# A change to a kernel

A Trainium2 kernel in raw Bass for eight cores. Each change is traced through the code before it is run; then its result is given, and at the end why.

## The reference

~~~python
import numpy as np
import jax
import jax.numpy as jnp
def _softmax(x, axis=-1):
    return jax.nn.softmax(x, axis=axis)
def _gelu(x):
    return jax.nn.gelu(x, approximate=True)
def _silu(x):
    return jax.nn.silu(x)
def _sigmoid(x):
    return jax.nn.sigmoid(x)
def _layernorm(x, axis=-1, eps=1e-5):
    m = jnp.mean(x, axis=axis, keepdims=True)
    v = jnp.var(x, axis=axis, keepdims=True)
    return (x - m) / jnp.sqrt(v + eps)
def _scatter_add(tgt, idx, src, axis=0):
    return tgt.at[idx].add(src)
def _segment_sum(src, seg, n):
    return jax.ops.segment_sum(src, seg, n)
kernel_name = 'mk_seq_preln_d1_jaxref_2048_46e308'
def setup_inputs(seed: int = 0):
    np.random.seed(seed)
    _w = jnp.asarray
    def _L0_attn_setup():
        import jax, jax.numpy as jnp
        import numpy as np
        from jax import lax
        B, N, D = (4, 4096, 2048)
        E = 128
        H = D // E
        CHUNK = 64
        EPS = 1e-06
        def rmsnorm(x, w):
            var = jnp.mean(jnp.square(x), axis=-1, keepdims=True)
            return x * lax.rsqrt(var + EPS) * w
        def chunked_gla(q, v, log_f):
            b, n, h, e = q.shape
            nc = n // CHUNK
            k = 1.0 - jnp.exp(log_f)
            def to_chunks(t):
                return t.reshape(b, nc, CHUNK, h, e).transpose(1, 0, 2, 3, 4)
            qs, ks_, vs, lfs = map(to_chunks, (q, k, v, log_f))
            A = jnp.cumsum(lfs, axis=2)
            mask = jnp.tril(jnp.ones((CHUNK, CHUNK), dtype=bool))
            def step(S, xs):
                qc, kc, vc, Ac = xs
                q_dec = qc * jnp.exp(Ac)
                k_dec = kc * jnp.exp(-Ac)
                scores = jnp.einsum('bthe,bshe->bhts', q_dec, k_dec)
                scores = jnp.where(mask[None, None], scores, 0.0)
                o_intra = jnp.einsum('bhts,bshe->bthe', scores, vc)
                o_inter = jnp.einsum('bthe,bhef->bthf', q_dec, S)
                A_last = Ac[:, -1]
                k_rem = kc * jnp.exp(A_last[:, None] - Ac)
                S_new = jnp.exp(A_last)[..., None] * S + jnp.einsum('bthe,bthf->bhef', k_rem, vc)
                return (S_new, o_intra + o_inter)
            S0 = jnp.zeros((b, h, e, e), dtype=q.dtype)
            _, o = lax.scan(step, S0, (qs, ks_, vs, A))
            return o.transpose(1, 0, 2, 3, 4).reshape(b, n, h, e)
        key = jax.random.key(seed)
        ks = jax.random.split(key, 6)
        std = 0.02
        x = jax.random.normal(ks[0], (B, N, D), dtype=jnp.float32)
        Wq = jax.random.normal(ks[1], (D, D), dtype=jnp.float32) * std
        Wk = jax.random.normal(ks[2], (D, D), dtype=jnp.float32) * std
        Wv = jax.random.normal(ks[3], (D, D), dtype=jnp.float32) * std
        Wo = jax.random.normal(ks[4], (D, D), dtype=jnp.float32) * std
        norm_w = jnp.ones((D,), dtype=jnp.float32)
        return {'x': x, 'Wq': Wq, 'Wk': Wk, 'Wv': Wv, 'Wo': Wo, 'norm_w': norm_w}
    _L0_attn_in = _L0_attn_setup()
    def _L0_ffn_setup():
        import jax, jax.numpy as jnp
        import numpy as np
        B, S, DIM = (2, 2048, 2048)
        INTER = 1024
        E = 8
        K = 2
        N_SHARED = 1
        ROUTE_SCALE = 1.0
        key = jax.random.key(seed)
        ks = jax.random.split(key, 8)
        s_in = 1.0 / np.sqrt(DIM)
        s_hid = 1.0 / np.sqrt(INTER)
        return {'x': jax.random.normal(ks[0], (B, S, DIM), dtype=jnp.float32), 'gate_w': jax.random.normal(ks[1], (E, DIM), dtype=jnp.float32) * s_in, 'w1': jax.random.normal(ks[2], (E, INTER, DIM), dtype=jnp.float32) * s_in, 'w2': jax.random.normal(ks[3], (E, DIM, INTER), dtype=jnp.float32) * s_hid, 'w3': jax.random.normal(ks[4], (E, INTER, DIM), dtype=jnp.float32) * s_in, 'ws1': jax.random.normal(ks[5], (N_SHARED * INTER, DIM), dtype=jnp.float32) * s_in, 'ws2': jax.random.normal(ks[6], (DIM, N_SHARED * INTER), dtype=jnp.float32) * s_hid, 'ws3': jax.random.normal(ks[7], (N_SHARED * INTER, DIM), dtype=jnp.float32) * s_in}
    _L0_ffn_in = _L0_ffn_setup()
    _d = {
        "L0_attn_x": _L0_attn_in["x"],
        "L0_attn_Wq": _L0_attn_in["Wq"],
        "L0_attn_Wk": _L0_attn_in["Wk"],
        "L0_attn_Wv": _L0_attn_in["Wv"],
        "L0_attn_Wo": _L0_attn_in["Wo"],
        "L0_attn_norm_w": _L0_attn_in["norm_w"],
        "L0_ffn_gate_w": _L0_ffn_in["gate_w"],
        "L0_ffn_w1": _L0_ffn_in["w1"],
        "L0_ffn_w2": _L0_ffn_in["w2"],
        "L0_ffn_w3": _L0_ffn_in["w3"],
        "L0_ffn_ws1": _L0_ffn_in["ws1"],
        "L0_ffn_ws2": _L0_ffn_in["ws2"],
        "L0_ffn_ws3": _L0_ffn_in["ws3"],
    }
    _x0 = _d["L0_attn_x"]
    _d["L0_attn_x"] = jax.random.normal(jax.random.fold_in(jax.random.key(seed), 1), (4, 4096, 2048), dtype=_x0.dtype)
    del _x0
    return _d
def reference(L0_attn_x, L0_attn_Wq, L0_attn_Wk, L0_attn_Wv, L0_attn_Wo, L0_attn_norm_w, L0_ffn_gate_w, L0_ffn_w1, L0_ffn_w2, L0_ffn_w3, L0_ffn_ws1, L0_ffn_ws2, L0_ffn_ws3):
    def _L0_attn_ref(x, Wq, Wk, Wv, Wo, norm_w):
        import jax, jax.numpy as jnp
        import numpy as np
        from jax import lax
        B, N, D = (4, 4096, 2048)
        E = 128
        H = D // E
        CHUNK = 64
        EPS = 1e-06
        def rmsnorm(x, w):
            var = jnp.mean(jnp.square(x), axis=-1, keepdims=True)
            return x * lax.rsqrt(var + EPS) * w
        def chunked_gla(q, v, log_f):
            b, n, h, e = q.shape
            nc = n // CHUNK
            k = 1.0 - jnp.exp(log_f)
            def to_chunks(t):
                return t.reshape(b, nc, CHUNK, h, e).transpose(1, 0, 2, 3, 4)
            qs, ks_, vs, lfs = map(to_chunks, (q, k, v, log_f))
            A = jnp.cumsum(lfs, axis=2)
            mask = jnp.tril(jnp.ones((CHUNK, CHUNK), dtype=bool))
            def step(S, xs):
                qc, kc, vc, Ac = xs
                q_dec = qc * jnp.exp(Ac)
                k_dec = kc * jnp.exp(-Ac)
                scores = jnp.einsum('bthe,bshe->bhts', q_dec, k_dec)
                scores = jnp.where(mask[None, None], scores, 0.0)
                o_intra = jnp.einsum('bhts,bshe->bthe', scores, vc)
                o_inter = jnp.einsum('bthe,bhef->bthf', q_dec, S)
                A_last = Ac[:, -1]
                k_rem = kc * jnp.exp(A_last[:, None] - Ac)
                S_new = jnp.exp(A_last)[..., None] * S + jnp.einsum('bthe,bthf->bhef', k_rem, vc)
                return (S_new, o_intra + o_inter)
            S0 = jnp.zeros((b, h, e, e), dtype=q.dtype)
            _, o = lax.scan(step, S0, (qs, ks_, vs, A))
            return o.transpose(1, 0, 2, 3, 4).reshape(b, n, h, e)
        b, n, d = x.shape
        q = jax.nn.silu(x @ Wq.T)
        f = jax.nn.sigmoid(x @ Wk.T)
        log_f = jax.nn.log_sigmoid(f)
        v = x @ Wv.T
        q, v, log_f = (t.reshape(b, n, H, E) for t in (q, v, log_f))
        o = chunked_gla(q, v, log_f)
        o = o.reshape(b, n, d)
        o = rmsnorm(o, norm_w)
        return o @ Wo.T
    def _L0_ffn_ref(x, gate_w, w1, w2, w3, ws1, ws2, ws3):
        import jax, jax.numpy as jnp
        import numpy as np
        B, S, DIM = (2, 2048, 2048)
        INTER = 1024
        E = 8
        K = 2
        N_SHARED = 1
        ROUTE_SCALE = 1.0
        shape = x.shape
        xf = x.reshape(-1, DIM)
        scores = jax.nn.softmax(xf @ gate_w.T, axis=-1)
        weights, idx = jax.lax.top_k(scores, K)
        weights = weights * ROUTE_SCALE
        h = jnp.einsum('td,eid->eti', xf, w1)
        g = jax.nn.silu(h) * jnp.einsum('td,eid->eti', xf, w3)
        eo = jnp.einsum('eti,edi->etd', g, w2)
        comb = jnp.einsum('tke,tk->te', jax.nn.one_hot(idx, E, dtype=xf.dtype), weights)
        y = jnp.einsum('etd,te->td', eo, comb)
        z = jax.nn.silu(xf @ ws1.T) * (xf @ ws3.T) @ ws2.T
        return (y + z).reshape(shape)
    x = L0_attn_x
    x = x + _L0_attn_ref(_layernorm(x, axis=-1), L0_attn_Wq, L0_attn_Wk, L0_attn_Wv, L0_attn_Wo, L0_attn_norm_w)
    x = x + _L0_ffn_ref(_layernorm(x, axis=-1), L0_ffn_gate_w, L0_ffn_w1, L0_ffn_w2, L0_ffn_w3, L0_ffn_ws1, L0_ffn_ws2, L0_ffn_ws3)
    return x
~~~

## The kernel

This version passes the check below. Parts that the changes do not touch are left out, as marked.

~~~python
from collections import deque
import numpy as np
import concourse.bass as bass
import concourse.mybir as mybir
from concourse.bass_utils import run_bass_kernel_spmd
from concourse.alu_op_type import AluOpType as OP
F32 = mybir.dt.float32
BF16 = mybir.dt.bfloat16
I32 = mybir.dt.int32
U32 = mybir.dt.uint32
AF = mybir.ActivationFunctionType
AX = mybir.AxisListType
D = 2048
H = 16
TOK = 2048
PRE = 384
CAP = 640
NX = 8
SLOTS = NX * CAP
EPS_LN = 1e-5
EPS_RMS = 4e-6
FAR = 65536.0
SMALL = 2.0 ** -32
BACK = 2.0 ** 64
SB0 = 16512
BLOCKS = [(8, 8, [(0, 512), (512, 512)])]
BLOCKS += [(e, CAP // 128, [(0, 256), (256, CAP - 256)]) for e in range(NX)]
BLOCKS += [(8, 8, [(0, 512), (512, 512)])]
NB = len(BLOCKS)
# ... lines 30 to 45 stand in the diff
AUSE = [ABUF[:_a].count(ABUF[_a]) for _a in range(24)]
MIXES = ((), (0,), (1, 2), (3,), (4, 5), (6,), (7, 8), (9,))
QH = [(0, 0), (1, 0), (0, 1), (1, 1), (0, 2), (1, 2), (2, 0), (2, 1), (2, 2), (3, 0), (3, 1), (3, 2),
      (4, 0), (4, 1), (0, 3), (4, 2)]
for _h in range(3, H):
    QH += [(1, _h), (2, _h), (3, _h)] + ([(0, _h + 1)] if _h + 1 < H else []) + [(4, _h)]
NG = len(QH)
SLOT = {qh: g for g, qh in enumerate(QH)}
NT = [4 if q else 3 for q, h in QH]
NS = [4 if q in (1, 2, 3) else 3 for q, h in QH]
ON, PH, TC = [], [], []
_at = {}
_on = _tc = 0
for _g, (_q, _h) in enumerate(QH):
    PH.append(_at.get(_h))
    TC.append(_tc)
    _tc += NS[_g]
    _on += 1 if _q else 0
    ON.append(_on)
    _at[_h] = _g
VAT = {0: [(0, 0, 0), (0, 0, 1)], 1: [(0, 1, 0), (0, 1, 1)], 2: [(1, 0, 0), (1, 0, 1)], 3: [(1, 1, 0), (1, 1, 1)],
       5: [(0, 2, 0), (0, 2, 1)], 6: [(1, 2, 0)], 7: [(1, 2, 1)], 8: [(0, 3, 0), (0, 3, 1)],
       9: [(1, 3, 0)], 10: [(1, 3, 1)], 11: [(0, 4, 0), (0, 4, 1)], 12: [(1, 4, 0)], 13: [(1, 4, 1)]}
_rest = [(j, b, a) for j in range(2, 8) for b in range(5) for a in range(2)]
for _g in range(15, NG):
# ... lines 71 to 74 left out
VN = {u: i for i, u in enumerate(VU)}
# ... lines 76 to 96 left out
for _i, _c in enumerate(COPIES):
    COPY_AT[COPY0 + _i * (SLOT[2, 15] - COPY0) // len(COPIES)].append(_c)
# ... lines 99 to 116 left out
class Kernel:
    def __init__(self):
# ... lines 119 to 139 left out
        at = lambda n, s, dt, o: nc.alloc_sbuf_tensor_at(n, s, dt, offset=SB0 + o)
# ... lines 141 to 148 left out
        self.v = [at("v%d" % i, [128, 19, 256], BF16, p) for i, p in enumerate((143360, 161280))]
        self.wv = [at("wv%d" % i, [128, 4096], BF16, p) for i, p in enumerate((153088, 122880))]
# ... lines 151 to 170 left out
        self.iden = at("iden", [128, 128], BF16, o)
# ... lines 172 to 179 left out
        self.G = at("G", [128, 2, 4], F32, o + 3488)
        self.ql = at("ql", [128, 2, 16], F32, o + 5088)
        self.st1 = at("st1", [128, 24], F32, o + 3584)
        self.st2 = at("st2", [128, 24], F32, o + 3712)
        self.mv2 = at("mv2", [128, 4], F32, o + 3808)
        self.lg = at("lg", [128, 8], F32, o + 3872)
        self.mx = at("mx", [128, 8], F32, o + 3904)
        self.ix = at("ix", [128, 8], U32, o + 3936)
        self.ex = at("ex", [128, 8], F32, o + 3968)
        self.rt = at("rt", [128, 16], F32, o + 4000)
        self.m12 = at("m12", [128, 2, 8], F32, o + 4064)
        self.mr = at("mr", [128, 2, 8], F32, o + 4128)
        self.sel = at("sel", [128, 8], BF16, o + 4192)
        self.cnt = at("cnt", [128, 8], F32, o + 4224)
        self.r8 = at("r8", [128, 8], F32, o + 4256)
        self.idx = at("idx", [128, 16, 2], I32, o + 4288)
        self.wts = at("wts", [128, 16, 2], F32, o + 4416)
        self.cov = at("cov", [128, 16, 8], F32, o + 4544)
        self.flag = at("flag", [128, 8], I32, o + 5056)
        self.Gs = at("Gs", [128, 2, 4], F32, o + 5216)
        self.wide = at("wide", [128, 8], I32, o + 5408)
        self.mvp = at("mvp", [128, NX1, 4], F32, o + 5440)
        self.rcol = at("rcol", [128, 32], F32, o + 5248)
        self.g0 = [at("g0_%d" % i, [128, 8, 512], BF16, p) for i, p in enumerate((114688, 122880))]
        self.xg = [at("xg%d" % i, [128, 16, CAP], BF16, 20480 * i) for i in range(2)]
# ... lines 205 to 210 stand in the diff
        gg = [at("gg%d" % i, [128, D], BF16, p)
              for i, p in enumerate((16384, 36864, 57344, 114688, 118784, 61440))]
        self.gg = [gg[0:2], gg[2:4], gg[4:6]]
        self.acc = [self.y1[0], self.y1[1]]
        self.acc += [at("acc%d" % (2 + i), [128, D], F32, p)
                     for i, p in enumerate((172032, 180224, 188416, 196608, 0, 8192, 40960, 49152))]
        ring = [163840, 167936] + [65536 + 4096 * i for i in range(12)] + [135168, 139264, 159744]
        self.wr = [at("wr%d" % i, [128, D], BF16, p) for i, p in enumerate(ring)]
        self.fx = at("fx", [128, 4, D], BF16, 0)
        self.f13 = [at("f13_%d" % i, [128, D], BF16, 16384 + 4096 * i) for i in range(2)]
        self.f2 = [at("f2_%d" % i, [128, D], BF16, 24576 + 4096 * i) for i in range(8)]
        self.fg = at("fg", [128, 8, 512], BF16, 57344)
        self.fs = at("fs", [128, 512], BF16, 65536)
        self.fo = at("fo", [128, D], F32, 66560)
        self.ps = nc.alloc_psum_tensor("ps", [128, 8, 512], F32)
        self.CONSTS = [0.25, -0.5, EPS_LN, EPS_RMS]
        for i, val in enumerate(self.CONSTS):
            nc.const_aps.register(F32, float(val), self.cst[:, i:i + 1])
        sem = nc.alloc_semaphore
        self.d_cst = sem("d_cst")
        self.d_xp = [sem("d_xp%d" % i) for i in range(NSTG)]
        self.d_wk = [sem("d_wk%d" % i) for i in range(3)]
        self.d_wq = [sem("d_wq%d" % i) for i in range(3)]
        self.d_wv = [[sem("d_wv%d_%d" % (i, j)) for j in range(2)] for i in range(2)]
# ... lines 235 to 243 left out
        self.d_eo = [sem("d_eo%d" % i) for i in range(2)]
# ... lines 245 to 247 left out
        self.d_wr = [sem("d_wr%d" % i) for i in range(NRING)]
# ... lines 249 to 301 left out
        self.t_y = sem("t_y")
# ... lines 303 to 307 left out
        self.a_eo = sem("a_eo")
        self.v_eo = sem("v_eo")
        self.v_z = sem("v_z")
        self.v_cmb = sem("v_cmb")
# ... lines 312 to 324 left out
        self.bank = {}
# ... lines 326 to 328 left out
    def halves(self, t, off, step, nt):
        return self.part(t, off, [[65, nt], [step, 2], [1, 64]])
    def groups(self, t, off, nt):
        return self.part(t, off, [[520, 2], [65, nt], [1, 64]])
    def tiles(self, t, nt):
        return self.part(t, 0, [[128, nt], [64, 2], [1, 64]])
    def pbf(self, b):
        return self.ps[:, b, :].bitcast(BF16)
    def take(self, t, key, freed):
        b, cond = self.banks.popleft()
        if cond:
            t.wait_ge(cond[0], cond[1])
        self.banks.append((b, freed))
        self.bank[key] = b
        return b
    def pe_ln(self, t, L):
        q, i = ln_tile(L)
        t.wait_ge(self.v_xn1, L + 1)
        for hf in range(2):
            b = self.take(t, ("ln", L, hf), (self.a_ln, 2 * L + hf + 1))
            for k in range(8):
                ins = t.transpose(self.pbf(b)[:, k * 128:(k + 1) * 128],
                                  self.xp[L % NSTG][:, (8 * hf + k) * 128:(8 * hf + k + 1) * 128],
                                  self.iden[:, :])
# ... lines 353 to 355 left out
    def pe_k(self, t, g):
# ... lines 357 to 360 left out
        b = self.take(t, ("k", g), (self.a_th1, g + 1))
# ... lines 362 to 376 left out
    def pe_v(self, t, u):
# ... lines 378 to 382 left out
        b = self.take(t, ("v", n), (self.a_v, n + 1))
# ... lines 384 to 395 left out
    def pe_wo(self, t, n, dg, f0=0, f1=16):
        if f0 == 0:
            t.wait_ge(self.a_sq, own(SLOT[n // 4 + 1, 15]))
            self.take(t, ("wo", n, dg), (self.v_y1, 4 * n + dg + 1))
        b = self.bank["wo", n, dg]
# ... lines 401 to 409 left out
    def pe_x2(self, t, n, take):
        t.wait_ge(self.v_xn2, n + 1)
        for hf in range(2):
            b = take(t, ("x2", n, hf), (self.a_x2, 2 * n + hf + 1))
            for k in range(8):
                ins = t.transpose(self.pbf(b)[:, k * 128:(k + 1) * 128],
                                  self.xn2[n % 3][:, (8 * hf + k) * 128:(8 * hf + k + 1) * 128],
                                  self.iden[:, :])
            ins.then_inc(self.t_x2, 1)
    def pe_gate(self, t, n, take):
        t.wait_ge(self.a_x2, 2 * n + 2)
        b = take(t, ("gate", n), (self.v_lg, n + 1))
# ... lines 422 to 425 left out
    def pe_rank(self, t, n, take):
        t.wait_ge(self.v_sel, n + 1)
        b = take(t, ("rank", n), (self.v_cnt, n + 1))
# ... lines 429 to 431 left out
    def pe_left(self, t, step, take):
        if step == 1:
            self.pe_gate(t, 14, take)
        elif step == 2:
            self.pe_x2(t, 15, take)
        elif step == 3:
            self.pe_rank(t, 14, take)
            self.pe_gate(t, 15, take)
        elif step == 6:
            self.pe_rank(t, 15, take)
# ... lines 442 to 451 left out
    def pe_kt(self, t, g):
        t.wait_ge(self.v_kd, g + 1)
        b = self.take(t, ("kT", g), (self.a_kT, g + 1))
        for i in range(NS[g]):
            ins = t.transpose(self.pbf(b)[:, i * 128:(i + 1) * 128],
                              self.kd[:, i * 128:(i + 1) * 128], self.iden[:, :])
# ... lines 458 to 489 left out
    def pe_program(self, t):
# ... lines 491 to 542 left out
        for n in range(16):
            for dg in range(4):
# ... lines 545 to 551 left out
                if dg == 0 and n >= 2:
                    self.pe_gate(t, n - 2, self.take)
                if dg == 3 and n >= 2:
                    self.pe_rank(t, n - 2, self.take)
                if dg == 3 and n >= 1:
                    self.pe_x2(t, n - 1, self.take)
# ... lines 558 to 560 left out
        with t.If(r > CAP):
            self.pe_general(t)
    def pe_xg(self, t, e):
        for j in range(5):
            n = 5 * e + j
            t.wait_ge(self.d_xst[j], 16 * (e + 1))
            for hf in range(2):
                b = self.take(t, ("xg", n, hf), (self.v_xg if hf else self.a_xg, n + 1))
                for k in range(8):
                    ins = t.transpose(self.pbf(b)[:, k * 128:(k + 1) * 128],
                                      self.xst[j][:, (8 * hf + k) * 128:(8 * hf + k + 1) * 128],
                                      self.iden[:, :])
            ins.then_inc(self.t_xg, 1)
    def pe_ffn(self, t):
        self.banks.appendleft((7, (self.a_rc, 2)))
        for b in range(NB):
            self.pe_hidden(t, b, BLOCKS[b][2])
            if b == 0:
                t.wait_ge(self.v_flag, 1)
                count = []
                one = t.to_reg(1)
                self.cols = [t.shape_register(e) for e in range(NX)]
                for e in range(NX):
                    width = t.value_load(self.wide[0:1, e:e + 1], min_val=NARROW, max_val=CAP - 256)
                    count.append(width)
                    t.move_shape([self.cols[e]], [[(one, width), (one, one), (one, one), (one, one)]])
            if b < NX:
                self.pe_xg(t, b)
            self.pe_down(t, b)
# ... lines 590 to 599 stand in the diff
            t.wait_ge(self.v_xg, 5 * b)
        for ic in range(8):
            for wh in range(2):
                c = 24 * b + 2 * ic + wh
                t.wait_ge(self.d_wr[c % NRING], 16 * (c // NRING + 1))
                for s, (off, w) in enumerate(splits):
                    n = HN[b, ic, s]
                    if b == 0 and ic == 0 and wh == 0:
                        t.wait_ge(self.a_x2, 8 * (s + 1))
                    if b == NB - 1 and ic == 0 and wh == 0:
                        t.wait_ge(self.d_s3x[s], 64)
                    bk = self.take(t, (wh, b, ic, s), (self.v_g, n) if wh else (self.a_sil, n))
                    if s and 0 < b < NB - 1:
                        self.pe_tail(t, b, c, wh, bk)
                        continue
                    for k in range(16):
                        if b == 0:
                            rhs = self.s0x[s][:, :, k * 128:(k + 1) * 128]
                        elif b < NB - 1:
                            rhs = self.xg[(b - 1) % 2][:, k, off:off + w]
                        else:
                            rhs = self.s3x[s][:, :, k * 128:(k + 1) * 128]
                        ins = t.matmul(self.ps[:, bk, 0:w], self.wr[c % NRING][:, k * 128:(k + 1) * 128], rhs,
                                       start=(k == 0), stop=(k == 15))
                    ins.then_inc(self.t_u3 if wh else self.t_h, 1)
            if b == 0 and ic < 3:
                for step in LATE[ic]:
                    self.pe_left(t, step, self.take)
    def pe_tail(self, t, b, c, wh, bk):
        cols = self.cols[b - 1]
        for k in range(16):
            ins = t.matmul(self.ps[:, bk, 0:CAP - 256].shape_from_register(cols),
                           self.wr[c % NRING][:, k * 128:(k + 1) * 128],
                           self.xg[(b - 1) % 2][:, k, 256:CAP].shape_from_register(cols),
                           start=(k == 0), stop=(k == 15))
        ins.then_inc(self.t_u3 if wh else self.t_h, 1)
    def pe_down(self, t, b):
        nt, splits = BLOCKS[b][1], BLOCKS[b][2]
        t.wait_ge(self.v_g, HN[b, 7, len(splits) - 1])
# ... lines 639 to 645 stand in the diff
        n = YN[b, tt, dg]
# ... lines 647 to 656 stand in the diff
            if 0 < b < NB - 1:
                lhs = self.gb[:, ic, tt * 128:(tt + 1) * 128]
            else:
                lhs = (self.g3 if b else self.g0)[tt // 4][:, ic, (tt % 4) * 128:(tt % 4 + 1) * 128]
# ... lines 661 to 676 stand in the diff
        n = 0
        for e in range(NX):
            for blk in range(4):
                u = 4 * e + blk
                t.wait_ge(self.f_x, 64 * (u + 1))
                for ic in range(8):
                    t.wait_ge(self.f_w13, 32 * (8 * u + ic + 1))
                    if 8 * u + ic:
                        t.wait_ge(self.f_gd, 8 * u + ic)
                    for wh in range(2):
                        for k in range(16):
                            ins = t.matmul(ps[:, wh, :], self.f13[wh][:, k * 128:(k + 1) * 128],
                                           self.fx[:, :, k * 128:(k + 1) * 128],
                                           start=(k == 0), stop=(k == 15))
                    ins.then_inc(self.f_h, 1)
                t.wait_ge(self.f_w2, 128 * (u + 1))
                t.wait_ge(self.f_gd, 8 * (u + 1))
                for tt in range(4):
                    if n:
                        t.wait_ge(self.f_add, n)
                    for dg in range(4):
                        for ic in range(8):
                            ins = t.matmul(ps[:, 4 + dg, :], self.fg[:, ic, tt * 128:(tt + 1) * 128],
                                           self.f2[ic][:, dg * 512:(dg + 1) * 512],
                                           start=(ic == 0), stop=(ic == 7))
                    ins.then_inc(self.f_y, 1)
                    n += 1
    def act_ln(self, a, L):
        q, i = ln_tile(L)
        for hf in range(2):
            a.wait_ge(self.t_ln, 2 * L + hf + 1)
            b = self.bank["ln", L, hf]
            a.copy(self.x_of(q)[:, 8 * hf:8 * hf + 8, i * 128:(i + 1) * 128],
                   self.pbf(b).rearrange("p (k t) -> p k t", t=128)).then_inc(self.a_ln, 1)
# ... lines 711 to 732 left out
    def act_v(self, a, u):
# ... lines 734 to 742 left out
        a.copy(self.v[j % 2][:, r:r + m, :],
               self.ps[:, self.bank["v", n], 0:256 * m].rearrange("p (i e) -> p i e", e=256)
# ... lines 745 to 753 left out
    def act_th1(self, a, g):
# ... lines 755 to 760 left out
        a.activation(self.th[:, 0:w], self.ps[:, self.bank["k", g], 0:w], AF.Tanh,
# ... lines 762 to 779 left out
    def act_x2(self, a, n):
# ... lines 781 to 783 left out
        for hf in range(2):
            a.wait_ge(self.t_x2, 2 * n + hf + 1)
            a.copy(self.x2_of(n)[:, 1024 * hf:1024 * (hf + 1)],
                   self.pbf(self.bank["x2", n, hf])).then_inc(self.a_x2, 1)
# ... lines 788 to 793 left out
    def act_kt(self, a, g):
# ... lines 795 to 798 left out
        a.copy(self.kT[:, 0:w], self.pbf(self.bank["kT", g])[:, 0:w]).then_inc(self.a_kT, 1)
# ... lines 800 to 815 left out
    def act_program(self, a):
# ... lines 817 to 874 left out
        with a.If(r > CAP):
            a.wait_ge(self.f_go, 1)
            for n in range(8 * 4 * NX):
                a.wait_ge(self.f_h, n + 1)
                if n:
                    a.wait_ge(self.f_gd, n)
                a.activation(self.fs[:, :], self.ps[:, 0, :], AF.Silu).then_inc(self.f_sil, 1)
    def act_ffn(self, a):
        for b, (e, nt, splits) in enumerate(BLOCKS):
            for ic in range(8):
                for s, (off, w) in enumerate(splits):
                    n = HN[b, ic, s]
                    a.wait_ge(self.t_h, n)
                    if n > 2:
                        a.wait_ge(self.v_g, n - 2)
                    a.activation(self.sil[n % 2][:, 0:w], self.ps[:, self.bank[0, b, ic, s], 0:w],
                                 AF.Silu).then_inc(self.a_sil, 1)
                if b == 0 and ic == 0:
                    self.act_x2(a, 15)
                if b == 0 and ic < 2:
                    self.act_ex(a, 14 + ic)
            if b < NX:
                for j in range(5):
                    n = 5 * b + j
                    a.wait_ge(self.t_xg, n + 1)
                    a.copy(self.xg[b % 2][:, 0:8, j * 128:(j + 1) * 128],
# ... lines 901 to 914 stand in the diff
            v.wait_ge(self.v_ag1, L)
        for j in range(4):
            ins = v.bn_stats(self.st1[:, 6 * j:6 * j + 6], self.xp[L % NSTG][:, 512 * j:512 * (j + 1)])
        ins.then_inc(self.v_tmp, 1)
        self.nv_tmp += 1
        v.wait_ge(self.v_tmp, self.nv_tmp)
        v.bn_aggr(self.mvp[:, L, 0:2], self.st1[:, :]).then_inc(self.v_ag1, 1)
    def dve_norm(self, v, L):
        v.wait_ge(self.a_rs1, L + 1)
        src = self.xp[L % NSTG]
        v.tensor_scalar(src[:, :], src[:, :], self.mvp[:, L, 0:1], self.mvp[:, L, 3:4],
                        OP.subtract, OP.mult).then_inc(self.v_xn1, 1)
    def dve_gates(self, v, g):
        v.wait_ge(self.a_w, g + 1)
        f = self.groups(self.AB, 1, NT[g])
        w = self.groups(self.AB, 261, NT[g])
        v.tensor_scalar(f, f, 0.5, 0.5, OP.mult, OP.add)
        v.tensor_single_scalar(w, w, 1.0, OP.add).then_inc(self.v_f2, 1)
    def dve_chain(self, v, g):
        nt = NT[g]
        v.wait_ge(self.v_f2, g + 1)
        if g and own(g - 1):
            v.wait_ge(self.v_qt, own(g - 1))
        w = 780 + 65 * nt
# ... lines 939 to 945 left out
        v.tensor_tensor(self.tiles(self.kd, nt), self.halves(self.FW, 0, 781, nt),
                        self.halves(self.FW, 1, 779, nt), OP.subtract).then_inc(self.v_kd, 1)
    def dve_G(self, v, g):
        q, h = QH[g]
        nt = NT[g]
        Gt = self.G[:, g % 2, :]
        first = self.part(self.FW, 64, [[65, nt]])
        end = self.part(self.FW, 520 + 64, [[65, nt]])
# ... lines 954 to 960 left out
        ins = v.scalar_tensor_tensor(Gt[:, 1:nt], end[:, 0:nt - 1], BACK, first[:, 1:nt], OP.mult, OP.mult)
        if q < 4:
            ins = v.tensor_copy(self.ql[:, (q + 1) % 2, h:h + 1], end[:, nt - 1:nt])
        ins.then_inc(self.v_G, 1)
        if q:
            v.wait_ge(self.v_G, g + 1)
            v.tensor_scalar(self.Gs[:, g % 2, 0:nt], Gt[:, 0:nt], BACK, None, OP.mult).then_inc(self.v_Gs, 1)
# ... lines 968 to 1018 left out
    def dve_lg(self, v, n):
# ... lines 1020 to 1022 left out
        v.tensor_copy(self.lg[:, :], self.ps[:, self.bank["gate", n], 0:8]).then_inc(self.v_lg, 1)
# ... lines 1024 to 1044 left out
    def dve_rank(self, v, n):
        b = self.bank["rank", n]
# ... lines 1047 to 1053 left out
    def dve_place(self, v, n):
# ... lines 1055 to 1065 left out
        v.tensor_scalar(rt[:, 6:8], rt[:, 4:6], float(CAP), None, OP.is_ge)
        v.tensor_scalar(rt[:, 10:12], self.ex[:, 0:2], rt[:, 8:9], None, OP.mult)
        v.scalar_tensor_tensor(rt[:, 12:14], rt[:, 2:4], float(CAP), rt[:, 4:6], OP.mult,
# ... lines 1069 to 1080 left out
        ins = v.scalar_tensor_tensor(self.cov[:, n, :], self.m12[:, 1, :], rt[:, 15:16], self.mr[:, 0, :],
                                     OP.mult, OP.add)
        if n == 15:
# ... lines 1084 to 1090 left out
            v.tensor_scalar(self.wide[:, :], self.r8[:, :], float(CAP - 256), None, OP.min)
# ... lines 1092 to 1097 left out
    def dve_wo(self, v):
        v.wait_ge(self.a_rc, 1)
        for n in range(16):
# ... lines 1101 to 1104 left out
            for dg in range(4):
# ... lines 1106 to 1108 left out
                v.scalar_tensor_tensor(y[:, sl], self.ps[:, self.bank["wo", n, dg], :],
# ... lines 1110 to 1126 left out
    def dve_consts(self, v):
        for i, val in enumerate(self.CONSTS):
# ... lines 1129 to 1134 left out
        v.tensor_single_scalar(self.iden[:, :], self.xrow[:, :], 0.0, OP.is_equal)
# ... lines 1136 to 1147 left out
    def dve_program(self, v):
# ... lines 1149 to 1182 left out
        with v.If(r > CAP):
# ... lines 1184 to 1196 left out
    def dve_ffn(self, v):
        for b, (e, nt, splits) in enumerate(BLOCKS):
            for ic in range(8):
                for s, (off, w) in enumerate(splits):
# ... lines 1201 to 1203 left out
                    dst = (self.gb[:, ic, off:off + w] if 0 < b < NB - 1
                           else (self.g3 if b else self.g0)[s][:, ic, :])
                    v.tensor_tensor(dst, self.sil[n % 2][:, 0:w], self.ps[:, self.bank[1, b, ic, s], 0:w],
                                    OP.mult).then_inc(self.v_g, 1)
                if b == 0 and ic < 3:
                    if ic:
                        self.dve_rank(v, 13 + ic)
                    if ic < 2:
                        self.dve_lg(v, 14 + ic)
                    for step in LATE[ic]:
                        self.dve_left(v, step)
                if b == NB - 1:
                    for T in MIXES[ic]:
                        self.dve_mix(v, T)
            if b < NX:
                for j in range(5):
                    n = 5 * b + j
                    v.wait_ge(self.t_xg, n + 1)
                    v.tensor_copy(self.xg[b % 2][:, 8:16, j * 128:(j + 1) * 128],
                                  self.pbf(self.bank["xg", n, 1]).rearrange("p (k t) -> p k t", t=128)
                                  ).then_inc(self.v_xg, 1)
            if b == 0:
                for tt in range(nt):
                    y = self.acc[ABUF[tt]]
                    v.wait_ge(self.d_acc[ABUF[tt]], 16 * (AUSE[tt] + 1))
                    for dg in range(4):
                        sl = slice(dg * 512, (dg + 1) * 512)
                        v.wait_ge(self.t_y, YN[b, tt, dg])
# ... lines 1232 to 1245 stand in the diff
                    y = self.acc[ABUF[T + 8]]
                    if T < 14:
                        self.dve_mix(v, T + 2)
                    v.wait_ge(self.v_mix, T + 1)
                    for dg in range(4):
                        sl = slice(dg * 512, (dg + 1) * 512)
                        v.wait_ge(self.t_y, YN[b, tt, dg])
                        v.tensor_tensor(y[:, sl], self.ps[:, self.bank["y", b, tt, dg], :], y[:, sl],
                                        OP.add).then_inc(self.v_cmb, 1)
    def dve_general(self, v):
        v.wait_ge(self.f_go, 1)
        n = 0
        for e in range(NX):
            for blk in range(4):
                u = 4 * e + blk
                for ic in range(8):
                    v.wait_ge(self.f_sil, 8 * u + ic + 1)
                    if n:
                        v.wait_ge(self.f_y, n)
                    v.tensor_tensor(self.fg[:, ic, :], self.fs[:, :], self.ps[:, 1, :],
                                    OP.mult).then_inc(self.f_gd, 1)
                for tt in range(4):
                    v.wait_ge(self.f_y, n + 1)
                    v.wait_ge(self.f_ld, 16 * (n + 1))
                    for dg in range(4):
                        sl = slice(dg * 512, (dg + 1) * 512)
                        ins = v.scalar_tensor_tensor(self.fo[:, sl], self.ps[:, 4 + dg, :],
                                                     self.cov[:, 4 * blk + tt, e:e + 1], self.fo[:, sl],
# ... lines 1274 to 1284 left out
    def pool_wv(self, p, j):
# ... lines 1286 to 1289 left out
        for hf in range(2):
            p.dma_start(self.wv[w][:, 2048 * hf:2048 * (hf + 1)],
                        self.wv_t[j, :, 2048 * hf:2048 * (hf + 1)]).then_inc(self.d_wv[w][hf], 16)
# ... lines 1293 to 1314 left out
    def pool_gather(self, p, T):
        if T < 3:
            for i in range(2):
                p.wait_ge(self.d_eo[i], 16 * 20)
            p.wait_ge(self.d_x2, 16 * 16)
            p.wait_ge(self.t_gate, 16)
        else:
            p.wait_ge(self.v_mix, T - 2)
        for c in range(2):
            p.indirect_dma_start(self.gg[T % 3][c][:, :], None, self.eo[:, :],
                                 bass.IndirectOffsetOnAxis(self.idx[:, T, c:c + 1].bitcast(U32), 0),
                                 bounds_check=self.limit, oob_is_err=False).then_inc(self.d_gg[T % 3], 16)
    def pool_chunk(self, p, c):
        b, j = c // 24, c % 24
        e = BLOCKS[b][0]
        if c == 0:
            p.wait_ge(self.t_o, 64)
            p.wait_ge(self.d_cp, 16 * len(COPIES))
        elif c == 2:
            p.wait_ge(self.t_wo, 64)
        elif c == 14:
            for i in range(3):
                p.wait_ge(self.d_sc[i], 32 * len(range(i, 16, 3)))
            p.wait_ge(self.t_x2, 32)
        elif c == 16:
            p.wait_ge(self.d_x2, 16 * 16)
            p.wait_ge(self.t_gate, 16)
        elif c >= NRING:
            o, i = (c - NRING) // 24, (c - NRING) % 24
# ... lines 1344 to 1350 stand in the diff
        self.limit = p.to_reg(SLOTS - 1)
        p.iota(self.xrow[:, :], [[-1, 128]], channel_multiplier=1,
               allow_small_or_imprecise_dtypes=True).then_inc(self.p_iota, 1)
        p.iota(self.iota8[:, :], [[1, 8]], channel_multiplier=0,
               allow_small_or_imprecise_dtypes=True).then_inc(self.p_iota, 1)
        for L in range(7):
            self.pool_x(p, L)
        self.pool_wk(p, 0)
        self.pool_wq(p, 0)
        self.pool_wv(p, 0)
        self.pool_x(p, 7)
        self.pool_wk(p, 1)
        self.pool_x(p, 8)
        self.pool_wv(p, 1)
        self.pool_wq(p, 1)
        p.dma_start(self.nw[:, :], self.nw_t[:, :]).then_inc(self.d_cst, 16)
        p.dma_start(self.gw[:, :], self.gw_t[:, :]).then_inc(self.d_cst, 16)
        self.pool_x(p, 9)
        self.pool_x(p, 10)
        self.pool_wk(p, 2)
        self.pool_x(p, 11)
        self.pool_wq(p, 2)
        for L in range(12, NX1):
            self.pool_x(p, L)
        for g, (q, h) in enumerate(QH):
# ... lines 1376 to 1394 left out
        for c in range(14, 24 * NB):
            if c == 24 * NB - 6:
                for T in range(3):
                    self.pool_gather(p, T)
            if c == 24 * NB - 2:
# ... lines 1400 to 1405 left out
        with p.If(r > CAP):
# ... lines 1407 to 1443 left out
    def sp_acc(self, s, a):
# ... lines 1445 to 1454 left out
        else:
            s.wait_ge(self.t_u3, HN[NB - 1, 7, 1])
# ... lines 1457 to 1459 left out
    def sp_out(self, s, a):
# ... lines 1461 to 1465 left out
        else:
            if T < 8:
                s.wait_ge(self.v_mix, T + 1)
            else:
                s.wait_ge(self.v_cmb, 4 * (T - 7))
            dst = self.out
        s.dma_start(dst[T * 128:(T + 1) * 128, :], self.acc[b][:, :]).then_inc(self.d_out[b], 16)
    def sp_last(self, s):
        for dg in range(4):
            sl = slice(dg * 512, (dg + 1) * 512)
            s.wait_ge(self.v_cmb, 29 + dg)
            s.dma_start(self.out[15 * 128:16 * 128, sl], self.acc[ABUF[23]][:, sl]).then_inc(
                self.d_out[ABUF[23]], 16)
    def sp_xst(self, s, e, j):
# ... lines 1480 to 1485 left out
        r = e * CAP + j * 128
        s.dma_start(self.xst[j][:, :], self.xs[r:r + 128, :]).then_inc(self.d_xst[j], 16)
    def sp_program(self, s):
# ... lines 1489 to 1497 left out
        self.sp_wo(s, 2)
        self.sp_wo(s, 3)
        for n in range(16):
            self.sp_y1(s, n)
            if n + 2 < 16:
                self.sp_x(s, n + 2)
            if n:
                self.sp_x2(s, n - 1)
        self.sp_x2(s, 15)
        self.sp_acc(s, 0)
        self.sp_acc(s, 1)
        for j in range(5):
            self.sp_xst(s, 0, j)
        for a in range(2, 5):
            self.sp_acc(s, a)
        for a in range(8):
            self.sp_out(s, a)
            if a + 5 < 8:
                self.sp_acc(s, a + 5)
            if a < 5:
                self.sp_xst(s, 1, a)
        for e in range(NX):
            if 1 <= e < NX - 1:
                for j in range(5):
# ... lines 1522 to 1529 stand in the diff
                    s.wait_ge(self.t_u3, HN[7, 7, 1])
                    s.wait_ge(self.d_x2, 16 * 16)
                    s.dma_start(self.s3x[0][:, tt, :], self.x2d[8 + tt, :, :]).then_inc(self.d_s3x[0], 16)
                if e == 2:
                    self.sp_acc(s, 8 + tt)
            if e == 6:
                s.wait_ge(self.t_xg, 40)
                for tt in range(4):
                    s.dma_start(self.s3x[1][:, tt, :], self.x2d[12 + tt, :, :]).then_inc(self.d_s3x[1], 16)
        self.sp_acc(s, 13)
        for a in range(8, 23):
            self.sp_out(s, a)
            if a < 14:
                self.sp_acc(s, a + 6)
            if a == 15:
                for i in range(20, 24):
                    self.sp_acc(s, i)
        self.sp_last(s)
        for i in range(9):
            s.wait_ge(self.d_out[i], 16 * ABUF.count(i))
        s.wait_ge(self.d_out[9], 64)
        s.wait_ge(self.v_flag, 1)
        r = s.value_load(self.flag[0:1, 0:1])
        with s.If(r > CAP):
            s.wait_ge(self.t_y, YN[NB - 1, 7, 3])
            s.nop().then_inc(self.f_go, 1)
            n = 0
            for e in range(NX):
                for blk in range(4):
# ... lines 1559 to 1563 left out
                    for tt in range(4):
                        T = 4 * blk + tt
# ... lines 1566 to 1630 left out
~~~

## The check

Each version is built for the chip and then run in the instruction-level simulator with its race detector on. The run must end, and the outputs must be finite and agree with the reference within bounds. A version can fail by a data race, a semaphore race, a deadlock, NaN or inf, wrong values, a read of memory that it has not written, or a refusal by the build. The simulator fills memory that was never written with NaN and refuses most reads of bytes that still belong to an earlier tile.

## Change 1, to the kernel above

~~~diff
--- before.py
+++ after.py
@@ -30,16 +30,25 @@
 NARROW = 128
 HN = {}
 YN = {}
+EN = {}
 _h = _y = 0
 for _b, (_e, _nt, _sp) in enumerate(BLOCKS):
     for _ic in range(8):
         for _s in range(len(_sp)):
             _h += 1
             HN[_b, _ic, _s] = _h
-    for _t in range(_nt):
+    for _t in ((0, 1, 2, 4, 3) if _nt == 5 else range(_nt)):
         for _d in range(4):
             _y += 1
             YN[_b, _t, _d] = _y
+    if _nt == 5:
+        for _d in range(2):
+            _y += 1
+            YN[_b, 5, _d] = _y
+        for _i, _t in enumerate((0, 1, 2, 4, 3, 5)):
+            for _d in range(2 if _t < 5 else 1):
+                EN[_b, _t, _d] = 11 * (_b - 1) + 2 * _i + _d + 1
+    YN[_b] = YN[_b, 3 if _nt == 5 else _nt - 1, 3]
 NRING = 17
 NACC = 10
 ABUF = [0, 1, 2, 3, 4, 0, 1, 2] + [3, 4, 0, 1, 2, 5] + [3, 4, 0, 1, 2, 5] + [6, 7, 8, 9]
@@ -205,6 +214,7 @@
         self.xst = [at("xst%d" % i, [128, D], BF16, 40960 + 4096 * i) for i in range(5)]
         self.gb = at("gb", [128, 8, CAP], BF16, 114688)
         self.eos = [at("eos%d" % i, [128, D], BF16, p) for i, p in enumerate((124928, 131072))]
+        self.yT = at("yT", [128, D], BF16, 61440)
         self.sil = [at("sil%d" % i, [128, 512], BF16, o + 1024 + 1024 * i) for i in range(2)]
         self.s3x = [at("s3x%d" % i, [128, 4, D], BF16, p) for i, p in enumerate((0, 40960))]
         self.g3 = [at("g3_%d" % i, [128, 8, 512], BF16, p) for i, p in enumerate((20480, 28672))]
@@ -590,10 +600,18 @@
             if 0 < b < NB - 1:
                 banks = deque(self.banks)
                 with t.If(count[b - 1] > 256):
-                    self.pe_fifth(t, b, True)
+                    t.move_shape([self.cols[b - 1]],
+                                 [[(one, count[b - 1] - 256), (one, one), (one, one), (one, one)]])
+                    self.pe_yt(t, b, True)
+                    for dg in range(4):
+                        self.pe_y(t, b, 3, dg)
+                    self.pe_back(t, b, 8)
                 self.banks = banks
                 with t.Else():
-                    self.pe_fifth(t, b, False)
+                    self.pe_yt(t, b, False)
+                    for dg in range(4):
+                        self.pe_y(t, b, 3, dg)
+                    self.pe_back(t, b, 1)
     def pe_hidden(self, t, b, splits):
         if 0 < b < NB - 1:
             t.wait_ge(self.a_xg, 5 * b)
@@ -639,7 +657,7 @@
         for ic in range(8):
             c = 24 * b + 16 + ic
             t.wait_ge(self.d_wr[c % NRING], 16 * (c // NRING + 1))
-        for tt in range(4 if nt == 5 else nt):
+        for tt in range(3 if nt == 5 else nt):
             for dg in range(4):
                 self.pe_y(t, b, tt, dg)
     def pe_y(self, t, b, tt, dg):
@@ -647,10 +665,10 @@
         if b == 0:
             freed = (self.v_z, n)
         elif b < NB - 1:
-            m = (b - 1) * 10 + tt * 2 + dg // 2 + 1
+            m = EN[b, tt, dg // 2]
             freed = (self.v_eo, m) if dg % 2 else (self.a_eo, m)
         else:
-            freed = (self.v_cmb, n - YN[NB - 2, CAP // 128 - 1, 3])
+            freed = (self.v_cmb, n - YN[NB - 2, 5, 1])
         bk = self.take(t, ("y", b, tt, dg), freed)
         for ic in range(8):
             c = 24 * b + 16 + ic
@@ -661,16 +679,34 @@
             ins = t.matmul(self.ps[:, bk, :], lhs, self.wr[c % NRING][:, dg * 512:(dg + 1) * 512],
                            start=(ic == 0), stop=(ic == 7))
         ins.then_inc(self.t_y, 1)
-    def pe_fifth(self, t, b, some):
+    def pe_yt(self, t, b, some):
+        cols = self.cols[b - 1]
         for dg in range(4):
-            if some:
-                self.pe_y(t, b, 4, dg)
+            m = EN[b, 4, dg // 2]
+            bk = self.take(t, ("y", b, 4, dg), (self.v_eo, m) if dg % 2 else (self.a_eo, m))
+            if not some:
+                t.matmul(self.ps[:, bk, 0:8], self.gb[:, 0, 0:128], self.wr[(24 * b + 16) % NRING][:, 0:8],
+                         start=True, stop=True).then_inc(self.t_y, 1)
                 continue
-            m = (b - 1) * 10 + 8 + dg // 2 + 1
-            bk = self.take(t, ("y", b, 4, dg), (self.v_eo, m) if dg % 2 else (self.a_eo, m))
-            c = 24 * b + 16
-            t.matmul(self.ps[:, bk, 0:8], self.gb[:, 0, 0:128], self.wr[c % NRING][:, 0:8],
-                     start=True, stop=True).then_inc(self.t_y, 1)
+            for f in range(4 * dg, 4 * dg + 4):
+                for ic in range(8):
+                    c = 24 * b + 16 + ic
+                    ins = t.matmul(self.ps[:, bk, f % 4 * 128:(f % 4 + 1) * 128].shape_from_register(cols),
+                                   self.wr[c % NRING][:, f * 128:(f + 1) * 128],
+                                   self.gb[:, ic, 512:CAP].shape_from_register(cols),
+                                   start=(ic == 0), stop=(ic == 7))
+            ins.then_inc(self.t_y, 1)
+    def pe_back(self, t, b, n):
+        t.wait_ge(self.a_eo, EN[b, 4, 1])
+        t.wait_ge(self.v_eo, EN[b, 4, 1])
+        for hf in range(2):
+            m = EN[b, 5, 0]
+            bk = self.take(t, ("y", b, 5, hf), (self.v_eo, m) if hf else (self.a_eo, m))
+            for k in range(n):
+                f = 8 * hf + k
+                ins = t.transpose(self.pbf(bk)[:, k * 128:(k + 1) * 128], self.yT[:, f * 128:(f + 1) * 128],
+                                  self.iden[:, :])
+            ins.then_inc(self.t_y, 1)
     def pe_general(self, t):
         ps = self.ps
         t.wait_ge(self.f_go, 1)
@@ -901,14 +937,18 @@
                            self.pbf(self.bank["xg", n, 0]).rearrange("p (k t) -> p k t", t=128)
                            ).then_inc(self.a_xg, 1)
             if 0 < b < NB - 1:
-                for tt in range(nt):
+                for tt in (0, 1, 2, 4, 3):
                     m = (b - 1) * 5 + tt
-                    if m >= 2:
+                    if m >= 2 and tt < 4:
                         a.wait_ge(self.d_eo[m % 2], 16 * (m // 2))
                     for dg in (0, 2):
                         a.wait_ge(self.t_y, YN[b, tt, dg])
-                        a.copy(self.eos[m % 2][:, dg * 512:(dg + 1) * 512],
+                        a.copy((self.eos[m % 2] if tt < 4 else self.yT)[:, dg * 512:(dg + 1) * 512],
                                self.ps[:, self.bank["y", b, tt, dg], :]).then_inc(self.a_eo, 1)
+                m = (b - 1) * 5 + 4
+                a.wait_ge(self.d_eo[m % 2], 16 * (m // 2))
+                a.wait_ge(self.t_y, YN[b, 5, 0])
+                a.copy(self.eos[m % 2][:, 0:1024], self.pbf(self.bank["y", b, 5, 0])).then_inc(self.a_eo, 1)
     def dve_stats(self, v, L):
         v.wait_ge(self.d_xp[L % NSTG], 16 * (L // NSTG + 1))
         if L:
@@ -1232,14 +1272,19 @@
                         v.tensor_tensor(y[:, sl], self.ps[:, self.bank["y", b, tt, dg], :], y[:, sl],
                                         OP.add).then_inc(self.v_z, 1)
             elif b < NB - 1:
-                for tt in range(nt):
+                for tt in (0, 1, 2, 4, 3):
                     m = (b - 1) * 5 + tt
-                    if m >= 2:
+                    if m >= 2 and tt < 4:
                         v.wait_ge(self.d_eo[m % 2], 16 * (m // 2))
                     for dg in (1, 3):
                         v.wait_ge(self.t_y, YN[b, tt, dg])
-                        v.tensor_copy(self.eos[m % 2][:, dg * 512:(dg + 1) * 512],
+                        v.tensor_copy((self.eos[m % 2] if tt < 4 else self.yT)[:, dg * 512:(dg + 1) * 512],
                                       self.ps[:, self.bank["y", b, tt, dg], :]).then_inc(self.v_eo, 1)
+                m = (b - 1) * 5 + 4
+                v.wait_ge(self.d_eo[m % 2], 16 * (m // 2))
+                v.wait_ge(self.t_y, YN[b, 5, 1])
+                v.tensor_copy(self.eos[m % 2][:, 1024:D],
+                              self.pbf(self.bank["y", b, 5, 1])).then_inc(self.v_eo, 1)
             else:
                 for tt in range(nt):
                     T = 8 + tt
@@ -1344,7 +1389,7 @@
             if i < 16:
                 p.wait_ge(self.t_u3, HN[o, i // 2, len(BLOCKS[o][2]) - 1])
             else:
-                p.wait_ge(self.t_y, YN[o, BLOCKS[o][1] - 1, 3])
+                p.wait_ge(self.t_y, YN[o])
         src = self.wcb[CPY[e, j], :, :] if (e, j) in CPY else self.w_block(e, j)
         p.dma_start(self.wr[c % NRING][:, :], src).then_inc(self.d_wr[c % NRING], 16)
     def pool_program(self, p):
@@ -1522,8 +1567,9 @@
                     self.sp_xst(s, e + 1, j)
             for tt in range(5):
                 m = 5 * e + tt
-                s.wait_ge(self.a_eo, 2 * (m + 1))
-                s.wait_ge(self.v_eo, 2 * (m + 1))
+                done = EN[e + 1, tt, 1] if tt < 4 else EN[e + 1, 5, 0]
+                s.wait_ge(self.a_eo, done)
+                s.wait_ge(self.v_eo, done)
                 r = e * CAP + tt * 128
                 s.dma_start(self.eo[r:r + 128, :], self.eos[m % 2][:, :]).then_inc(self.d_eo[m % 2], 16)
                 if e == 6 and tt < 4:
~~~

### Trace

1. Hunks in order.
 - Tables: `YN` runs tiles 0,1,2,4,3 plus two entries for a pseudo-tile 5. `EN` is new, and `YN[_b]` is new.
 - `yT`: [128, 2048] BF16 at 61440.
 - `pe_ffn`: both branches run `pe_yt`, tile 3 and `pe_back`. The If branch rewrites a shape register.
 - `pe_down`: three tiles instead of four.
 - `pe_y`: the freeing counts change.
 - `pe_fifth` becomes `pe_yt` and `pe_back`.
 - ACT and DVE: tile 4 goes to `yT`, then tile 5 goes from `pbf` to `eos`.
 - Pool: the ring wait uses `YN[o]`.
 - SP: the store waits use `EN`.

2. Tables. For b=1, EN is 1,2 / 3,4 / 5,6 for tiles 0,1,2, then 7,8 for tile 4, 9,10 for tile 3 and 11 for tile 5. ACT increments `a_eo` for dg 0 and 2 of five tiles plus once, which is 11, and DVE does the same with `v_eo`. Block 4 starts at 34 and ends at 44. Block 8 starts at 78 and ends at 88. Each expert adds 22 to `t_y`: 12+4+4+2. PE issues 12 in `pe_down`, 4 in `pe_yt`, 4 for tile 3 and 2 in `pe_back`. The last block frees with `n - YN[NB - 2, 5, 1]`, giving 1 to 32. The counts agree.

3. Space for `yT`: bytes 61440 to 65535. `xst[4]` ends at 61440 and the ring restarts at 65536. `gg[5]` shares these bytes. Its gather at T=2 waits for both `d_eo` at 320, meaning all 40 stores. Those follow the evictions, which follow the transposes that read `yT`. `fg` overlaps only in the general path, after the last output. An 8192-byte accumulator cannot lie in the 4096-byte gap. The exact `s0x` placement is left out, but block 0's hidden matmuls, its last readers, precede block 1's `yT` writes through `t_y`.

4. Does anything overwrite `yT` early? ACT and DVE write block b+1's `yT` after `t_y >= YN[b+1,4,dg]`. PE issues those matmuls after block b's transposes, and the Trainium skill's TensorE page says matmuls complete in program order. In the other direction `pe_back` waits for `EN[b, 4, 1]` on both semaphores, so all 2048 columns are written. Closed.

5. The arithmetic of `pe_yt`: stationary `wr[:, f*128:(f+1)*128]` is hidden × feature, moving `gb[:, ic, 512:CAP]` is hidden × token, and the output is feature × token. Column `f % 4 * 128` of bank dg lands at `dg*512 + (f%4)*128 = f*128` of `yT`. `pe_back` transposes f=0..7 into bank 0 and f=8..15 into bank 1, so `eos` receives token rows with features in order. Four groups share a bank, but each finishes its eight matmuls before the next `start`. The Trainium skill's PSUM page says `first_mm` clears bits and leaves data, so the completed sums survive.

6. Shape register: with a width of 300, slots to 555 used to be read by the tail as 256 plus 300. The rewrite gives 44, covering 512 to 555. At 384 it gives 128. The hidden tail for this block has already been issued, and the register serves only this expert. The expression's static lower bound is 128-256 = -128, though the branch executes only above 256. The printed lines show no builder check on that.

7. Bank rotation: both branches start from the same deque and make ten takes. With eight banks, `pe_back` hf=0 reuses the bank taken by `pe_yt` dg=0, freed by `a_eo >= EN[b,4,0]`, and hf=1 reuses dg=1's bank, freed by `v_eo >= EN[b,4,0]`. `pe_back` has already waited for 8 in block 1. Each new bank has a single evicting engine, and the next take waits for that engine.

8. Cycle check on `eos`: for m=3 ACT needs `d_eo[1] >= 16`, which is store 1 and needs EN 4. For m=4 it needs `d_eo[0] >= 32`, which are stores 0 and 2 and need EN 6. For m=5 it needs `d_eo[1] >= 32`, stores 1 and 3, and store 3 needs 10. None of them depends on the blocked copy. PE's wait for 8 needs only tile-4 evictions, issued before tile 3's on both engines. No cycle.

9. Weights and `gb`: `YN[o]` is tile 3's last increment, after `pe_yt`'s reads. `pe_back` reads no ring buffer. DVE has passed `YN[b,3,3]` and `YN[b,5,1]` before block b+1's `gb` writes.

10. What does the Else branch leave in a back bank? `pe_yt` writes fp32 columns 0:8 of each bank, and the rest remains older fp32 data. ACT and DVE copy it as fp32 to `yT`, which is finite there. `pe_back(t, b, 1)` then writes bf16 columns 0:128 only, which is words 0 to 63. The copies nevertheless read `self.pbf(self.bank["y", b, 5, 0])`, all 1024 bf16 values, and likewise hf=1.

11. What are words 64 to 511? The hf=0 bank is `pe_yt` dg=0's. Eight takes before that it held tile 1's fp32 result for dg=0 (12 direct takes, then dg=0 is the thirteenth, and eight earlier is the fifth). PE wrote all 512 words there with 16-term-deep fp32 sums of products. Read through `pbf`, every word also yields its low mantissa half as a bf16. These halves are nearly uniform, and exponent bits all ones occur about once in 256. Over 128 partitions × 448 words that is about 224 NaN or inf patterns per bank. The former code read these stale words only as fp32, which kept them finite.

12. Is Else taken? Each expert expects 2048·2/8 = 512 rows, and the branch asks for more than 512, so about half of the experts go to Else. The NaN values pass through `a.copy` and `tensor_copy` into `eos`, and by DMA into `eo` rows 512 to 639 of that expert. These slots hold no token, so a gather of valid indices skips them and the final output may stay finite. The check, however, also covers NaN or inf on the way.

13. Weighing: orders, banks, counts and layout hold. The If branch writes all 1024 bf16 columns of each back bank. The one fault is the Else branch's reinterpretation of stale fp32 as bf16, practically certain on this data and independent of schedule. The forecast is non-finite values in the copy out of PSUM; the doubt is whether unused rows count, along with the unseen builder bound check.

Verdict before the run: it produces NaN or inf (chance of passing: 36 in 100).

### Result

The version produced NaN or inf.

~~~text
NonfiniteError: ps has 205 nan elements, 0.156402587890625%
~~~

## Trying a fix

Steps 10 and 11 found it: the 205 NaN elements of `ps` are 0.1564 percent of 128 × 1024, one `pbf` read of a back bank that `pe_back(t, b, 1)` left stale. A repair can write all 1024 columns, which eight transposes of the finite `yT` do.

~~~diff
--- before.py
+++ after.py
@@ -612,5 +612,5 @@
                     for dg in range(4):
                         self.pe_y(t, b, 3, dg)
-                    self.pe_back(t, b, 1)
+                    self.pe_back(t, b, 8)
     def pe_hidden(self, t, b, splits):
         if 0 < b < NB - 1:
~~~

Eight transposes per half fill both back banks with bf16 values. Their source is finite: in Else each `pe_yt` bank still holds tile 1's full fp32 result beyond columns 0:8, and `pe_back` waits until all of `yT` is written. Takes, increments and bytes stay unchanged, and the resulting rows hold no token. What remains is a second fault later in the run, for instance in the If branch's rewritten shape register or its unseen bounds; that seems less likely. Chance of passing: 87 in 100.

The patched version passed the check.

The pass confirms that full back banks end the NaN; the patched version was not run on a chip. The patch cures the partial write: each half now transposes eight blocks of `yT`. It gives up the Else arm's short form, sixteen transposes per such expert against two. The forecast's "tile 1's full fp32 result" assumes eight banks in rotation, set in left-out lines. The run does not show whether the If arm executed.

## Why change 1 failed

By IEEE arithmetic, a finite fp32 word keeps a finite high half when split into two bf16 values, but its low half is mantissa bits that may spell NaN. Before the change, `eos` took this tile through fp32 copies, so leftover words stayed finite. The Else rows of `eo` are ones that no token should index, so the chip's outputs would likely be unharmed; only the checker objects.

The trace in hindsight. The verdict before the run was right, and for the right cause; steps 10 and 11 decided it. One detail of step 11 is false: "16-term-deep fp32 sums of products". `pe_y` accumulates eight matmuls (`ic` over 8). Its 224 holds: 128 × 448 / 256.

The result settles the first doubt in step 13: a non-finite read counts even for rows that no token uses. The pass settles the bound doubt of step 6, since `count[b - 1] - 256` is unchanged in the patched version. Step 12's claim that about half of the experts take Else rested on an expectation; the failure shows only that at least one did. Step 7's eight banks and the `s0x` placement of step 3 rested on left-out lines.

To carry over. When a placeholder branch fills a PSUM bank only partly and its reader switches from fp32 to a bf16 view, compare written with read bytes and ask what the leftover fp32 low halves mean as bf16.
